# A change to a kernel

A Trainium2 kernel in Tile for eight cores. Each change is traced through the code before it is run; then its result is given, and at the end why.

## The inputs

From the reference program:

~~~python
kernel_name = 'mk_adj_resnorm_d4_adj_r2_96770b'
~~~

The reference program's inputs, by name, type and shape, before any split over the cores:

~~~text
x: bfloat16 [8, 1024, 256]
adj: bfloat16 [8, 1024, 1024]
L0_gnn_W: bfloat16 [256, 512]
L1_gnn_Wv: bfloat16 [256, 256]
L1_gnn_bv: bfloat16 [256]
L1_gnn_aw: bfloat16 [512, 1]
L1_gnn_ab: bfloat16 [1]
L1_gnn_Wk: bfloat16 [3, 256, 256]
L1_gnn_bk: bfloat16 [3, 256]
L2_gnn_W1: bfloat16 [256, 256]
L2_gnn_b1: bfloat16 [256]
L2_gnn_W2: bfloat16 [256, 256]
L2_gnn_b2: bfloat16 [256]
L2_gnn_W3: bfloat16 [256, 256]
L2_gnn_b3: bfloat16 [256]
L3_gnn_Wq: bfloat16 [256, 256]
L3_gnn_bq: bfloat16 [256]
L3_gnn_Wk: bfloat16 [256, 256]
L3_gnn_bk: bfloat16 [256]
L3_gnn_Wv: bfloat16 [256, 256]
L3_gnn_bv: bfloat16 [256]
L3_gnn_Wo: bfloat16 [256, 256]
L3_gnn_bo: bfloat16 [256]
~~~

## The kernel

This version passes the check below.

~~~python
from contextlib import ExitStack
from concourse import mybir, bass
from concourse.masks import make_identity
BF = mybir.dt.bfloat16
F32 = mybir.dt.float32
AF = mybir.ActivationFunctionType
ALU = mybir.AluOpType
N, F, NT, H, D = 1024, 256, 8, 8, 32
def input_shard_spec():
    ax = ("core_a", "core_b", "hbm")
    return {"x": (ax, None, None), "adj": (ax, None, None)}
def kernel(tc, ins, outs):
    nc = tc.nc
    out = outs[0]
    with tc.sbuf_pool(name="cst", bufs=1) as C, \
            tc.sbuf_pool(name="wrk", bufs=3) as W, \
            ExitStack() as ES:
        PG = ES.enter_context(tc.psum_pool(name="pg", bufs=1))
        def ps_s(dtype=F32):
            return PS.tile([128, 1024], dtype, name="pss", tag="S", bufs=2)
        def ps_t(shape, dtype=F32):
            return PS.tile(shape, dtype, name="pst", tag="T", bufs=3)
        def ps_o(shape, dtype=F32):
            return PS.tile(shape, dtype, name="pso", tag="O", bufs=1)
        nc.scalar.preload_act_table_set("natural_log_exp_and_others")
        A = C.tile([128, NT, N], BF, name="A")
        X0 = C.tile([128, NT, 258], BF, name="X0")
        W0 = C.tile([128, 2, 512], BF, name="W0")
        xsrc = ins["x"][0].rearrange("(t p) f -> p t f", p=128)
        nc.sync.dma_start(out=X0[:, 0:4, 0:256], in_=xsrc[:, 0:4])
        nc.scalar.dma_start(out=W0[:], in_=ins["L0_gnn_W"].rearrange("(t p) f -> p t f", p=128))
        nc.sync.dma_start(out=X0[:, 4:8, 0:256], in_=xsrc[:, 4:8])
        WV1 = C.tile([128, 2, 256], BF, name="WV1")
        AWB = C.tile([128, 512], BF, name="AWB")
        BVB = C.tile([128, 256], BF, name="BVB")
        ABB = C.tile([128, 1], BF, name="ABB")
        WK = C.tile([128, 2, 3, 256], BF, name="WK")
        BKB = C.tile([128, 3, 256], BF, name="BKB")
        W2 = C.tile([128, 3, 2, 256], BF, name="W2")
        B3 = C.tile([128, 256], BF, name="B3")
        WQT = C.tile([128, 4, 2, 256], BF, name="WQT")
        BO3 = C.tile([128, 256], BF, name="BO3")
        BR = C.tile([10, 128], BF, name="BR")
        nc.scalar.dma_start(out=WV1[:], in_=ins["L1_gnn_Wv"].rearrange("(t p) f -> p t f", p=128))
        nc.scalar.dma_start(out=AWB[:], in_=ins["L1_gnn_aw"].rearrange("f o -> o f").broadcast_to([128, 512]))
        nc.scalar.dma_start(out=BVB[:], in_=ins["L1_gnn_bv"].rearrange("(o f) -> o f", o=1).broadcast_to([128, 256]))
        nc.scalar.dma_start(out=ABB[:], in_=ins["L1_gnn_ab"].rearrange("(o f) -> o f", o=1).broadcast_to([128, 1]))
        AT = C.tile([128, NT, N], BF, name="AT")
        for i in range(NT):
            nc.sync.dma_start_transpose(out=AT[:, :, i * 128:(i + 1) * 128], in_=ins["adj"][0, i * 128:(i + 1) * 128, :])
        for k in range(3):
            nc.sync.dma_start(out=WK[:, :, k, :], in_=ins["L1_gnn_Wk"][k].rearrange("(t p) f -> p t f", p=128))
        for k in range(3):
            nc.sync.dma_start(out=BKB[:, k, :], in_=ins["L1_gnn_bk"][k:k + 1, :].broadcast_to([128, 256]))
        for k, nm in enumerate(["L2_gnn_W1", "L2_gnn_W2", "L2_gnn_W3"]):
            nc.sync.dma_start(out=W2[:, k], in_=ins[nm].rearrange("(t p) f -> p t f", p=128))
        for k, nm in enumerate(["L2_gnn_b1", "L2_gnn_b2", "L3_gnn_bq", "L3_gnn_bk", "L3_gnn_bv"]):
            nc.sync.dma_start(out=BR[2 * k:2 * k + 2, :], in_=ins[nm].rearrange("(t p) -> t p", t=2))
        for k, nm in enumerate(["L3_gnn_Wq", "L3_gnn_Wk", "L3_gnn_Wv", "L3_gnn_Wo"]):
            nc.sync.dma_start_transpose(out=WQT[:, k], in_=ins[nm][:, :])
        for tl, nm in [(B3, "L2_gnn_b3"), (BO3, "L3_gnn_bo")]:
            nc.sync.dma_start(out=tl[:], in_=ins[nm].rearrange("(o f) -> o f", o=1).broadcast_to([128, 256]))
        for i in range(NT):
            nc.sync.dma_start(out=A[:, i, :], in_=ins["adj"][0, i * 128:(i + 1) * 128, :])
        ONE = C.tile([128, 128], BF, name="ONE")
        nc.vector.memset(ONE[:], 1.0)
        ID = C.tile([128, 128], BF, name="ID")
        make_identity(nc, ID[:])
        E5 = C.tile([128, 1], F32, name="E5")
        nc.gpsimd.memset(E5[:], 1e-5)
        MH = C.tile([128, 2], F32, name="MH")
        nc.gpsimd.memset(MH[:], -0.5)
        LNE = C.tile([128, 1], F32, name="LNE")
        nc.gpsimd.memset(LNE[:], -27.631021115928547)
        ONE7 = C.tile([128, 128], BF, name="ONE7")
        nc.gpsimd.memset(ONE7[:], 1.0 / 128)
        nc.gpsimd.memset(X0[:, :, 256:257], 1.0)
        X1 = C.tile([128, NT, 258], BF, name="X1")
        nc.gpsimd.memset(X1[:, :, 256:257], 1.0)
        V = C.tile([128, NT, H, D + 1], BF, name="V")
        nc.gpsimd.memset(V[:, :, :, D:D + 1], 1.0)
        def copy(e, dst, src):
            if e == "v":
                nc.vector.tensor_copy(out=dst, in_=src)
            else:
                nc.scalar.copy(out=dst, in_=src)
        def stats(ys):
            mv = W.tile([128, 2, 2], F32, name="mv", bufs=6)
            st = W.tile([128, 2, 6], F32, name="st")
            for a, y in enumerate(ys):
                nc.vector.bn_stats(out=st[:, a, :], in_=y)
            for a in range(len(ys)):
                nc.vector.bn_aggr(out=mv[:, a, :], in_=st[:, a, :])
            return mv
        def rstd(mv, n=1):
            lv = W.tile([128, 2], F32, name="lv")
            rs = W.tile([128, 2], F32, name="rs", bufs=6)
            nc.scalar.activation(out=lv[:, 0:n], in_=mv[:, 0:n, 1], func=AF.Ln, bias=E5[:], scale=1.0)
            nc.scalar.activation(out=rs[:, 0:n], in_=lv[:, 0:n], func=AF.Exp, scale=-0.5)
            return rs
        def apply_v(dst, y, mv, rs, a):
            nc.vector.tensor_scalar(out=dst, in0=y, scalar1=mv[:, a, 0:1], scalar2=rs[:, a:a + 1], op0=ALU.subtract, op1=ALU.mult)
        def xT_tiles(xT, Xt, t0, n, e):
            pt = bank([128, 2, 256], BF)
            for a in range(n):
                for f in range(2):
                    nc.tensor.transpose(pt[:, f, a * 128:(a + 1) * 128], Xt[:, t0 + a, f * 128:(f + 1) * 128], ID[:])
            copy(e, xT[:, :, t0 * 128:(t0 + n) * 128], pt[:, :, 0:n * 128])
        PA, LN = {}, {}
        def bank(shape, dtype=F32, tag="B"):
            return PG.tile(shape, dtype, name="pg", tag=tag, bufs={"B": 5, "Q": 2}[tag])
        def agg(i, lhs, rhs, n, js=range(NT)):
            if i not in PA:
                PA[i] = bank([128, n])
            for j in js:
                nc.tensor.matmul(PA[i][:], lhsT=lhs[:, j, i * 128:(i + 1) * 128], rhs=rhs(j), start=(j == 0), stop=(j == NT - 1))
        def ln_a(p, src, Xres, fast=False):
            LN[p] = t = W.tile([128, 2, 256], BF, name="y2")
            if fast:
                nc.vector.scalar_tensor_tensor(out=t[:], in0=src[:], scalar=0.0, in1=Xres[:, 2 * p:2 * p + 2, 0:256], op0=ALU.max, op1=ALU.add)
            else:
                nc.scalar.activation(out=t[:], in_=src[:], func=AF.Relu)
        def ln_add(p, Xres):
            nc.vector.tensor_tensor(out=LN[p][:], in0=LN[p][:], in1=Xres[:, 2 * p:2 * p + 2, 0:256], op=ALU.add)
        def ln_st(p):
            t = LN[p]
            LN[p] = (t, stats([t[:, 0, :], t[:, 1, :]]))
        def ln_b(p, Xres):
            ln_add(p, Xres)
            ln_st(p)
        def ln_c(p):
            t, mv = LN[p]
            LN[p] = (t, mv, rstd(mv, 2))
        def ln_d(p, Xd):
            t, mv, rs = LN[p]
            for a in range(2):
                apply_v(Xd[:, 2 * p + a, 0:256], t[:, a, :], mv, rs, a)
        def heat(n):
            w = bank([128, 512])
            for _ in range(n):
                nc.tensor.matmul(w[:], lhsT=ONE[:], rhs=ONE[:].unsqueeze(1).broadcast_to([128, 4, 128]), start=True, stop=True)
        heat(11)
        R0 = C.tile([128, NT], F32, name="R0")
        DG = C.tile([128, NT], F32, name="DG")
        def deg0(i):
            nc.vector.tensor_scalar(out=DG[:, i:i + 1], in0=PA[i][:, 256:257], scalar1=1e-6, scalar2=None, op0=ALU.max)
            nc.vector.reciprocal(out=R0[:, i:i + 1], in_=DG[:, i:i + 1])
        PP, PT, PH1 = {}, {}, {}
        def scaled(i, r, e):
            if i % 2 == 0:
                PP[i // 2] = W.tile([128, 2, 256], BF, name="pp")
            dst = PP[i // 2][:, i % 2, :]
            if e == "a":
                nc.scalar.activation(out=dst, in_=PA[i][:, 0:256], func=AF.Copy, scale=r[:, i:i + 1])
            else:
                nc.vector.tensor_scalar(out=dst, in0=PA[i][:, 0:256], scalar1=r[:, i:i + 1], scalar2=None, op0=ALU.mult)
        def ppT(p, e):
            PT[p] = t = W.tile([128, 2, 256], BF, name="pT")
            xT_tiles(t, PP[p], 0, 2, e)
        WJI = C.tile([128, 2, 2], F32, name="WJI")
        CB = C.tile([128, 1], F32, name="CB")
        CB2 = C.tile([128, 2], F32, name="CB2")
        WJB = C.tile([128, 2, 2], BF, name="WJB")
        WIB = C.tile([128, 2, 128], BF, name="WIB")
        BKS = C.tile([128, 256], BF, name="BKS")
        def score_f(f):
            scr = W.tile([128, 256], F32, name="scr", bufs=1)
            for k in range(2):
                nc.vector.tensor_tensor_reduce(out=scr[:], in0=WV1[:, f, :], in1=AWB[:, k * 256:(k + 1) * 256],
                                               op0=ALU.mult, op1=ALU.add, scale=1.0, scalar=0.0, accum_out=WJI[:, f, k:k + 1])
        def score_c():
            scr = W.tile([128, 256], F32, name="scr", bufs=1)
            for k in range(2):
                nc.vector.tensor_tensor_reduce(out=scr[:], in0=BVB[:], in1=AWB[:, k * 256:(k + 1) * 256],
                                               op0=ALU.mult, op1=ALU.add, scale=1.0, scalar=0.0, accum_out=CB2[:, k:k + 1])
        def score_w():
            nc.vector.tensor_copy(out=WJB[:], in_=WJI[:])
            nc.vector.tensor_scalar(out=CB[:], in0=CB2[:, 0:1], scalar1=CB2[:, 1:2], scalar2=None, op0=ALU.add)
            for f in range(2):
                nc.vector.tensor_scalar(out=WIB[:, f, :], in0=ONE[:], scalar1=WJI[:, f, 1:2], scalar2=None, op0=ALU.mult)
            nc.vector.tensor_tensor(out=CB[:], in0=CB[:], in1=ABB[:], op=ALU.add)
            bks = W.tile([128, 256], F32, name="scr2", bufs=1)
            nc.gpsimd.tensor_tensor(out=bks[:], in0=BKB[:, 0, :], in1=BKB[:, 1, :], op=ALU.add)
            nc.gpsimd.tensor_tensor(out=BKS[:], in0=bks[:], in1=BKB[:, 2, :], op=ALU.add)
        MS = tc.manual_schedule(engines={mybir.EngineType.PE, mybir.EngineType.Activation, mybir.EngineType.DVE, mybir.EngineType.Pool})
        MS.__enter__()
        xT0 = C.tile([128, 2, N], BF, name="xT0", tag="xT", bufs=2)
        W0T = C.tile([128, 2, 2, 256], BF, name="W0T")
        xT1 = C.tile([128, 2, N], BF, name="xT1", tag="xT", bufs=2)
        for p in range(2):
            xT_tiles(xT0, X0, 2 * p, 2, "va"[p % 2])
        for f in range(2):
            pt = bank([128, 2, 256], BF)
            for q, hf in enumerate((0, 1)):
                for o in range(2):
                    nc.tensor.transpose(pt[:, q, o * 128:(o + 1) * 128], W0[:, o, hf * 256 + f * 128: hf * 256 + (f + 1) * 128], ID[:])
            copy("va"[f], W0T[:, f], pt[:])
        for p in range(2, 4):
            xT_tiles(xT0, X0, 2 * p, 2, "va"[p % 2])
        SJ = C.tile([128, NT], F32, name="SJ")
        ESJ = C.tile([128, NT], F32, name="ESJ")
        EPS = C.tile([128, NT], F32, name="EPS")
        SI = {}
        AL = C.tile([128, NT, N], BF, name="AL", tag="AE")
        psj = PG.tile([128, NT, 2], F32, name="psj", tag="O", bufs=1)
        def sj(p):
            for t in (2 * p, 2 * p + 1):
                for f in range(2):
                    nc.tensor.matmul(psj[:, t, :], lhsT=xT1[:, f, t * 128:(t + 1) * 128], rhs=WJB[:, f, :], start=(f == 0), stop=(f == 1))
        def sjc(lo, n):
            q = slice(lo, lo + n)
            nc.vector.tensor_scalar(out=SJ[:, q], in0=psj[:, q, 0], scalar1=CB[:], scalar2=None, op0=ALU.add)
            nc.scalar.activation(out=ESJ[:, q], in_=SJ[:, q], func=AF.Exp, scale=0.2)
        def eps():
            nc.scalar.activation(out=EPS[:], in_=psj[:, :, 1], func=AF.Exp, bias=LNE[:], scale=-0.2)
        def si(hf):
            SI[hf] = ps = bank([128, 512], tag="Q")
            for f in range(2):
                nc.tensor.matmul(ps[:], lhsT=WIB[:, f, :], rhs=xT1[:, f, hf * 512:(hf + 1) * 512], start=(f == 0), stop=(f == 1))
        EX = {}
        def alpha_e(j, hf):
            EX[j, hf] = e = W.tile([128, N], BF, name="e", tag="bw", bufs=8)[:, 0:512]
            nc.scalar.activation(out=e, in_=SI[hf][:], func=AF.Exp, bias=SJ[:, j:j + 1], scale=0.8)
        def alpha_s(js, hf):
            for j in js:
                nc.vector.tensor_scalar(out=EX[j, hf], in0=EX[j, hf], scalar1=ESJ[:, j:j + 1], scalar2=None, op0=ALU.max)
        def alpha_t(js, hf, pool=()):
            cs = slice(hf * 512, (hf + 1) * 512)
            for j in js:
                eng = nc.gpsimd if j in pool else nc.vector
                eng.tensor_tensor(out=AL[:, j, cs], in0=EX[j, hf], in1=AT[:, j, cs], op=ALU.mult)
        def alpha_m(js, hf, pool=()):
            alpha_s(js, hf)
            alpha_t(js, hf, pool)
        x0r = lambda j: X0[:, j, 0:257]
        def s2(i):
            agg(i, AT, x0r, 257)
            deg0(i)
            scaled(i, R0, "a")
        PH0 = {}
        def h0x(p, a):
            t = 2 * p + a
            for f in range(2):
                nc.tensor.matmul(PH0[p][:, a, :], lhsT=xT0[:, f, t * 128:(t + 1) * 128], rhs=W0T[:, f, 0, :], start=(f == 0), stop=False)
        def h0_pre(p):
            PH0[p] = bank([128, 2, 256])
            h0x(p, 0)
        def h0(p, fast=False):
            if p not in PH0:
                h0_pre(p)
            ph = PH0[p]
            for a in range(2):
                if a == 1:
                    h0x(p, 1)
                for f in range(2):
                    nc.tensor.matmul(ph[:, a, :], lhsT=PT[p][:, f, a * 128:(a + 1) * 128], rhs=W0T[:, f, 1, :], start=False, stop=(f == 1))
            ln_a(p, ph, X0, fast)
        s2(0)
        score_f(0)
        s2(1)
        score_f(1)
        s2(2)
        ppT(0, "v")
        score_c()
        s2(3)
        h0(0)
        score_w()
        s2(4)
        ln_b(0, X0)
        ppT(1, "v")
        s2(5)
        ln_c(0)
        h0(1)
        ln_d(0, X1)
        s2(6)
        ln_b(1, X0)
        xT_tiles(xT1, X1, 0, 2, "a")
        ppT(2, "v")
        ln_c(1)
        s2(7)
        ln_d(1, X1)
        sj(0)
        h0(2)
        ppT(3, "v")
        xT_tiles(xT1, X1, 2, 2, "v")
        ln_add(2, X0)
        sj(1)
        si(0)
        sjc(0, 4)
        ln_st(2)
        alpha_e(0, 0)
        h0(3, True)
        ln_c(2)
        alpha_e(1, 0)
        alpha_e(2, 0)
        ln_d(2, X1)
        ln_st(3)
        heat(4)
        xT_tiles(xT1, X1, 4, 2, "v")
        alpha_e(3, 0)
        ln_c(3)
        heat(1)
        sj(2)
        alpha_m((0, 1), 0, (0, 1))
        ln_d(3, X1)
        sjc(4, 2)
        alpha_e(4, 0)
        heat(1)
        xT_tiles(xT1, X1, 6, 2, "v")
        alpha_e(5, 0)
        alpha_s((2, 3), 0)
        sj(3)
        si(1)
        sjc(6, 2)
        alpha_t((2, 3), 0)
        alpha_e(6, 0)
        alpha_e(7, 0)
        alpha_m((4, 5), 0, (5,))
        eps()
        alpha_m((6, 7), 0)
        RD = C.tile([128, NT], F32, name="RD")
        P1T = C.tile([128, 2, N], BF, name="P1T", tag="ev6")
        Y = C.tile([128, NT, 256], BF, name="Y", tag="ev0")
        PA.clear()
        def rd(p):
            for i in (2 * p, 2 * p + 1):
                nc.vector.tensor_tensor(out=DG[:, i:i + 1], in0=PA[i][:, 256:257], in1=EPS[:, i:i + 1], op=ALU.add)
            nc.vector.reciprocal(out=RD[:, 2 * p:2 * p + 2], in_=DG[:, 2 * p:2 * p + 2])
        def mid1(p):
            rd(p)
            nc.vector.tensor_scalar(out=Y[:, 2 * p, :], in0=PA[2 * p][:, 0:256], scalar1=RD[:, 2 * p:2 * p + 1], scalar2=None, op0=ALU.mult)
            nc.scalar.activation(out=Y[:, 2 * p + 1, :], in_=PA[2 * p + 1][:, 0:256], func=AF.Copy, scale=RD[:, 2 * p + 1:2 * p + 2])
        x1r = lambda j: X1[:, j, 0:257]
        lo, hi = range(4), range(4, 8)
        for i in range(4):
            agg(i, AL, x1r, 257, lo)
        for j in range(4):
            alpha_e(j, 1)
        alpha_m((0, 1), 1)
        for i in range(4):
            agg(i, AL, x1r, 257, hi)
        for j in range(4, 8):
            alpha_e(j, 1)
        alpha_m((2, 3), 1, (3,))
        mid1(0)
        alpha_m((4, 5), 1, (5,))
        mid1(1)
        alpha_m((6, 7), 1)
        for i in range(4, 8):
            agg(i, AL, x1r, 257, lo)
        xT_tiles(P1T, Y, 0, 2, "a")
        xT_tiles(P1T, Y, 2, 2, "v")
        for i in range(4, 8):
            agg(i, AL, x1r, 257, hi)
        mid1(2)
        mid1(3)
        X2 = C.tile([128, NT, F], BF, name="X2", tag="ev1")
        xT2 = C.tile([128, 2, N], BF, name="xT2", tag="xT", bufs=2)
        SP = [C.tile([128, NT, 256], BF, name=f"sp{k}", tag=("ev3", "ev4", "ev3")[k]) for k in range(2)]
        def support(hT, k, p, e="av"):
            ps = bank([128, 2, 256])
            for a in range(2):
                t = 2 * p + a
                for f in range(2):
                    nc.tensor.matmul(ps[:, a, :], lhsT=hT[:, f, t * 128:(t + 1) * 128], rhs=W2[:, k, f, :], start=(f == 0), stop=(f == 1))
            copy(e[p % 2], SP[k][:, 2 * p:2 * p + 2, :], ps[:])
        PA.clear()
        yr = lambda j: Y[:, j, :]
        for i in range(4):
            agg(i, AL, yr, 256, lo)
        for i in range(4):
            agg(i, AL, yr, 256, hi)
        def h1_pre(p):
            PH1[p] = ph = bank([128, 2, 256], tag="Q")
            nc.tensor.matmul(ph[:], lhsT=ONE7[:], rhs=BKS[:].unsqueeze(1).broadcast_to([128, 2, 256]), start=True, stop=False)
            for a in range(2):
                t = 2 * p + a
                for k, src in enumerate((xT1, P1T)):
                    for f in range(2):
                        nc.tensor.matmul(ph[:, a, :], lhsT=src[:, f, t * 128:(t + 1) * 128], rhs=WK[:, f, k, :], start=False, stop=False)
        def h1(p, fast=False):
            for a in range(2):
                for f in range(2):
                    nc.tensor.matmul(PH1[p][:, a, :], lhsT=PT[p][:, f, a * 128:(a + 1) * 128], rhs=WK[:, f, 2, :], start=False, stop=(a == 1 and f == 1))
            ln_a(p, PH1[p], X1, fast)
        PH = {}
        def hid(k, nh, hb, ms):
            if (k, nh, hb) not in PH:
                PH[k, nh, hb] = bank([128, 512], tag="BQ"[nh])
            for m in ms:
                nc.tensor.matmul(PH[k, nh, hb][:], lhsT=SP[k][:, m, hb * 128:(hb + 1) * 128], rhs=AT[:, m, nh * 512:(nh + 1) * 512],
                                 start=(m == 0), stop=(m == NT - 1))
        def act(k, nh, hb):
            dst = HT[k][:, hb, nh * 512:(nh + 1) * 512]
            src = PH[k, nh, hb][:]
            b = BT[:, 2 * k + hb:2 * k + hb + 1]
            if hb == 0:
                nc.vector.tensor_scalar(out=dst, in0=src, scalar1=b, scalar2=0.0, op0=ALU.add, op1=ALU.max)
            else:
                nc.scalar.activation(out=dst, in_=src, func=AF.Relu, bias=b, scale=1.0)
        HT = {}
        R = range
        def hid_pair(p):
            for nh in R(2):
                for hb in R(2):
                    hid(0, nh, hb, (2 * p, 2 * p + 1))
        for i in range(4):
            scaled(i, RD, "av"[i % 2])
        agg(4, AL, yr, 256)
        ppT(0, "a")
        h1_pre(0)
        agg(5, AL, yr, 256)
        h1(0)
        ppT(1, "v")
        ln_b(0, X1)
        scaled(4, RD, "a")
        scaled(5, RD, "v")
        h1_pre(1)
        ln_c(0)
        xT_tiles(P1T, Y, 4, 2, "a")
        xT_tiles(P1T, Y, 6, 2, "v")
        agg(6, AL, yr, 256)
        h1(1)
        ln_d(0, X2)
        ppT(2, "a")
        ln_b(1, X1)
        h1_pre(2)
        ln_c(1)
        agg(7, AL, yr, 256)
        scaled(6, RD, "a")
        scaled(7, RD, "v")
        h1(2)
        ln_d(1, X2)
        xT_tiles(xT2, X2, 0, 2, "a")
        ln_b(2, X1)
        h1_pre(3)
        ppT(3, "v")
        ln_c(2)
        support(xT2, 0, 0, "aa")
        xT_tiles(xT2, X2, 2, 2, "v")
        h1(3, True)
        ln_st(3)
        ln_d(2, X2)
        support(xT2, 0, 1, "aa")
        hid_pair(0)
        ln_c(3)
        xT_tiles(xT2, X2, 4, 2, "a")
        ln_d(3, X2)
        xT_tiles(xT2, X2, 6, 2, "v")
        hid_pair(1)
        support(xT2, 0, 2, "aa")
        support(xT2, 0, 3, "vv")
        hid_pair(2)
        pb = PG.tile([128, 10], BF, name="pb", tag="O", bufs=1)
        nc.tensor.transpose(pb[:], BR[:], ID[0:10, 0:10])
        BT = C.tile([128, 10], F32, name="BT")
        nc.scalar.copy(out=BT[:], in_=pb[:])
        BVL = C.tile([128, 2, 128], BF, name="BVL")
        for f in range(2):
            nc.vector.tensor_scalar(out=BVL[:, f, :], in0=ONE[:], scalar1=BT[:, 8 + f:9 + f], scalar2=None, op0=ALU.mult)
        HT[0] = C.tile([128, 2, N], BF, name="hT0", tag="xT", bufs=2)
        for nh in R(2):
            for hb in R(2):
                hid(0, nh, hb, R(6, 8))
                act(0, nh, hb)
        BTS = C.tile([128, 2], F32, name="BTS")
        nc.vector.tensor_scalar(out=BTS[:], in0=BT[:, 4:6], scalar1=2.0 * (D ** -0.5), scalar2=None, op0=ALU.mult)
        support(HT[0], 1, 0)
        support(HT[0], 1, 1)
        support(HT[0], 1, 2)
        support(HT[0], 1, 3)
        SP.append(C.tile([128, NT, 256], BF, name="sp2", tag="ev3"))
        HT[1] = C.tile([128, 2, N], BF, name="hT1", tag="xT", bufs=2)
        for hb in R(2):
            hid(1, 0, hb, R(4))
        for hb in R(2):
            hid(1, 0, hb, R(4, 8))
            act(1, 0, hb)
        hid(1, 1, 0, R(8))
        act(1, 1, 0)
        hid(1, 1, 1, R(4))
        support(HT[1], 2, 0)
        support(HT[1], 2, 1)
        hid(1, 1, 1, R(4, 8))
        act(1, 1, 1)
        pbo = bank([128, 256])
        for f in range(2):
            nc.tensor.matmul(pbo[:], lhsT=BVL[:, f, :], rhs=WQT[:, 3, f, :], start=(f == 0), stop=(f == 1))
        nc.vector.tensor_tensor(out=BO3[:], in0=pbo[:], in1=BO3[:], op=ALU.add)
        X3 = C.tile([128, NT, F], BF, name="X3", tag="X03")
        xT3 = C.tile([128, 2, N], BF, name="xT3", tag="xT", bufs=2)
        PA.clear()
        for i in R(NT):
            nc.gpsimd.tensor_tensor(out=X2[:, i, :], in0=X2[:, i, :], in1=B3[:], op=ALU.add)
        def agg2(i, js):
            if i not in PA:
                PA[i] = bank([128, 256])
            if 0 in js:
                nc.tensor.matmul(PA[i][:], lhsT=ID[:], rhs=X2[:, i, :], start=True, stop=False)
            for j in js:
                nc.tensor.matmul(PA[i][:], lhsT=AT[:, j, i * 128:(i + 1) * 128], rhs=SP[2][:, j, :], start=False, stop=(j == NT - 1))
        def pa2(i):
            return PA[i][:]
        def post2(*ts):
            mv = stats([pa2(t) for t in ts])
            LN[ts[0], 2] = (mv, rstd(mv, len(ts)))
        def apply2(*ts):
            mv, rs = LN[ts[0], 2]
            for a, t in enumerate(ts):
                apply_v(X3[:, t, :], pa2(t), mv, rs, a)
        agg2(0, R(4)), agg2(1, R(4))
        support(HT[1], 2, 2)
        support(HT[1], 2, 3)
        agg2(2, R(4)), agg2(3, R(4))
        agg2(0, R(4, 8)), agg2(1, R(4, 8))
        post2(0, 1)
        agg2(2, R(4, 8)), agg2(3, R(4, 8))
        post2(2, 3)
        apply2(0, 1)
        agg2(4, R(8)), agg2(5, R(8))
        apply2(2, 3)
        xT_tiles(xT3, X3, 0, 2, "a")
        post2(4, 5)
        agg2(6, R(8))
        xT_tiles(xT3, X3, 2, 2, "a")
        apply2(4, 5)
        post2(6)
        agg2(7, R(8))
        QT = C.tile([128, 2, N], BF, name="QT")
        KT = C.tile([128, 2, N], BF, name="KT")
        SC = 2.0 * (D ** -0.5)
        KT2 = C.tile([64, H, 512], BF, name="KT2", tag="XWK")
        QT2 = C.tile([64, H, N], BF, name="QT2", tag="AE")
        OH = C.tile([128, 4, 128], BF, name="OH")
        ohc = C.tile([128, 4], F32, name="ohc")
        nc.gpsimd.tensor_tensor(out=ohc[:], in0=ID[:, 64:68], in1=ID[:, 96:100], op=ALU.add)
        for h in range(4):
            nc.gpsimd.tensor_scalar(out=OH[:, h, :], in0=ONE[:], scalar1=ohc[:, h:h + 1], scalar2=None, op0=ALU.mult)
        PQ = [bank]
        def proj(k, ob, nh, e):
            p = PQ[0]([128, 512])
            cs = slice(nh * 512, (nh + 1) * 512)
            for f in range(2):
                nc.tensor.matmul(p[:], lhsT=WQT[:, k, f, ob * 128:(ob + 1) * 128], rhs=xT3[:, f, cs], start=(f == 0), stop=(f == 1))
            if e == "a":
                nc.scalar.activation(out=(QT, KT)[k][:, ob, cs], in_=p[:], func=AF.Identity,
                                     bias=BTS[:, ob:ob + 1] if k == 0 else BT[:, 6 + ob:7 + ob], scale=SC if k == 0 else 1.0)
            else:
                nc.vector.tensor_scalar(out=(QT, KT)[k][:, ob, cs], in0=p[:], scalar1=BT[:, 4 + 2 * k + ob:5 + 2 * k + ob],
                                        scalar2=SC if k == 0 else 1.0, op0=ALU.add, op1=ALU.mult)
        def vproj(t):
            p = PQ[0]([128, 256])
            for f in range(2):
                nc.tensor.matmul(p[:], lhsT=xT3[:, f, t * 128:(t + 1) * 128], rhs=WQT[:, 2, f, :], start=(f == 0), stop=(f == 1))
            copy("a", V[:, t, :, 0:D], p[:].rearrange("p (h d) -> p h d", h=H))
        def dup_k(a):
            for c in range(2):
                nc.sync.dma_start(out=KT2[32 * c:32 * c + 32].rearrange("p (g a) n -> p g a n", a=4)[:, :, a, :], in_=KT[32 * a:32 * a + 32, :, c * 512:(c + 1) * 512])
        def dup_q(a, nh):
            for c in range(2):
                nc.sync.dma_start(out=QT2[32 * c:32 * c + 32, :, nh * 512:(nh + 1) * 512].rearrange("p (g a) n -> p g a n", a=4)[:, :, a, :],
                                  in_=QT[32 * a:32 * a + 32, :, nh * 512:(nh + 1) * 512])
        proj(1, 0, 0, "a")
        post2(7)
        apply2(6)
        proj(0, 0, 0, "a")
        xT_tiles(xT3, X3, 4, 2, "v")
        proj(1, 1, 0, "a")
        vproj(0)
        apply2(7)
        vproj(1)
        vproj(2)
        xT_tiles(xT3, X3, 6, 2, "v")
        vproj(3)
        proj(1, 0, 1, "a")
        vproj(4)
        vproj(5)
        heat(2)
        ES.close()
        PS = ES.enter_context(tc.psum_pool(name="ps", bufs=1, reuse_waits="tile"))
        PQ[0] = lambda shape: PS.tile(shape, F32, name="pst", tag="T", bufs=3)
        OB = ps_o([128, 512])
        NU = NT * H
        NG = NU // 4
        DLY = 6
        SM, MG, MT, PO, PTS, CX, CT, YS, LNS, MB, TT, RZ, ST = {}, {}, {}, {}, {}, {}, {}, {}, {}, {}, {}, {}, {}
        for k in range(3):
            MB[k] = C.tile([128, 128], BF, name=f"mb{k}")
            nc.gpsimd.memset(MB[k][:], 0.0)
        EV = [C.tile([128, 8, F], BF, name=f"ev{i}", tag=f"ev{i}") for i in range(NT)]
        MN = [C.tile([128, F], BF, name=f"mn{i}") for i in range(NT)]
        with tc.collective(replica_groups=[list(range(8))], shared_outs=[e[:] for e in EV], sems=8) as cc:
            def qk(u):
                i, h = divmod(u, H)
                S = ps_s()
                SM[u] = S
                for c in range(2):
                    if i == 0:
                        b = 32 * (h % 4)
                        nc.tensor.matmul(S[:, c * 512:(c + 1) * 512], lhsT=QT[b:b + 32, h // 4, 0:128], rhs=KT[b:b + 32, h // 4, c * 512:(c + 1) * 512], start=True, stop=True)
                    else:
                        nc.tensor.matmul(S[:, c * 512:(c + 1) * 512], lhsT=QT2[32 * c:32 * c + 32, h, i * 128:(i + 1) * 128],
                                         rhs=KT2[32 * c:32 * c + 32, h, :], start=True, stop=True)
            def direct(u):
                return u // 4 == NG - 1
            def ttr(u):
                i, h = divmod(u, H)
                S = SM[u]
                g = u // 4
                if u % 4 == 0:
                    MG[g] = W.tile([128, 4], F32, name="mg", bufs=3)
                sm = W.tile([128, N], BF, name="sm", tag="bw", bufs=8)
                m = MG[g][:, u % 4:u % 4 + 1]
                nc.vector.tensor_tensor_reduce(out=sm[:], in0=S[:], in1=A[:, i, :], op0=ALU.mult, op1=ALU.max, scale=1.0, scalar=-3.0e38, accum_out=m)
                SM[u] = sm
                if not direct(u) and u % 4 == 3:
                    mb = MB[g % 3]
                    nc.gpsimd.tensor_scalar(out=mb[:].rearrange("p (c k) -> p c k", c=4)[:, 2:4, 0:4], in0=MG[g][:].unsqueeze(1).broadcast_to([128, 2, 4]),
                                            scalar1=-1.0, scalar2=None, op0=ALU.mult)
            def mtrans(g):
                pt = OB[:, 264:328].bitcast(BF)
                nc.tensor.transpose(pt, MB[g % 3][:], ID[:])
                mt = W.tile([128, 128], BF, name="mt", bufs=2)
                nc.scalar.copy(out=mt[64:128, :], in_=pt[64:128, :])
                MT[g] = mt
            def shift(u, c, start):
                g, h = divmod(u, 4)
                p0 = 64 + 32 * c
                nc.tensor.matmul(TT[u, c][:], lhsT=OH[p0:p0 + 32, h, :], rhs=MT[g][p0:p0 + 32, :].unsqueeze(1).broadcast_to([32, 4, 128]), start=start, stop=not start)
            def tr(u, c, start, stop):
                for k in range(4):
                    kt = 4 * c + k
                    nc.tensor.matmul(TT[u, c][:, k, :], lhsT=SM[u][:, kt * 128:(kt + 1) * 128], rhs=ID[:], start=start and k == 0, stop=stop and k == 3)
            def ex(u, c):
                if c == 0:
                    PTS[u] = W.tile([128, NT, 128], BF, name="PT", bufs=4)
                nc.scalar.activation(out=PTS[u][:, 4 * c:4 * c + 4, :], in_=TT[u, c][:], func=AF.Exp)
            def av(u):
                i, h = divmod(u, H)
                if h == 0:
                    PO[i] = OB[:, 0:264].rearrange("p (h d) -> p h d", h=H)
                for kt in range(NT):
                    nc.tensor.matmul(PO[i][:, h, :], lhsT=PTS[u][:, kt, :], rhs=V[:, kt, h, :], start=(kt == 0), stop=(kt == NT - 1))
            def sub_max(g, ks):
                for k in ks:
                    t = SM[4 * g + k]
                    nc.vector.tensor_scalar(out=t[:], in0=t[:], scalar1=MG[g][:, k:k + 1], scalar2=None, op0=ALU.subtract)
            def fin_h(i, h0, n):
                hs, rz = slice(h0, h0 + n), RZ[i][1]
                nc.vector.reciprocal(out=rz[:, hs], in_=PO[i][:, hs, D])
                nc.vector.tensor_tensor(out=CX[i][:, hs, :], in0=PO[i][:, hs, 0:D], in1=rz[:, hs].unsqueeze(2).broadcast_to([128, n, D]), op=ALU.mult)
            def fin_o(i, f, first):
                if first:
                    YS[i] = ps_s()[:, 0:256]
                    nc.tensor.matmul(YS[i], lhsT=ID[:], rhs=X3[:, i, :], start=True, stop=False)
                nc.tensor.matmul(YS[i], lhsT=CT[i][:, f, :], rhs=WQT[:, 3, f, :], start=False, stop=(f == 1))
            def fin_a(i):
                CX[i] = cx = W.tile([128, H, D], BF, name="cx", bufs=2)
                RZ[i] = (None, W.tile([128, H], F32, name="rz", bufs=2))
                if i == NT - 2:
                    fin_h(i, 0, 8)
                else:
                    cz = W.tile([128, H, D + 1], F32, name="cz", bufs=1)
                    nc.scalar.copy(out=cz[:], in_=PO[i])
                    RZ[i] = (cz, RZ[i][1])
            def fin_r(i):
                cz, rz = RZ[i]
                nc.vector.reciprocal(out=rz[:], in_=cz[:, :, D])
                nc.gpsimd.tensor_tensor(out=CX[i][:], in0=cz[:, :, 0:D], in1=rz[:].unsqueeze(2).broadcast_to([128, H, D]), op=ALU.mult)
            def fin_b(i, fs=(0, 1)):
                cxf = CX[i][:].rearrange("p h d -> p (h d)")
                pc = OB[:, 328:456].bitcast(BF).rearrange("p (f n) -> p f n", f=2)
                if 0 in fs:
                    CT[i] = W.tile([128, 2, 128], BF, name="cT", bufs=2)
                for f in fs:
                    nc.tensor.transpose(pc[:, f, :], cxf[:, f * 128:(f + 1) * 128], ID[:])
                fr = slice(fs[0], fs[-1] + 1)
                copy("v" if i >= NT - 2 else "a", CT[i][:, fr, :], pc[:, fr, :])
            def fin_c_half(i, hf):
                pp = OB[:, 264:392]
                for f in range(2):
                    nc.tensor.matmul(pp, lhsT=CT[i][:, f, :], rhs=WQT[:, 3, f, hf * 128:(hf + 1) * 128], start=(f == 0), stop=(f == 1))
                if hf == 0:
                    YS[i] = W.tile([128, 256], F32, name="y", bufs=2)
                yh = YS[i][:, hf * 128:(hf + 1) * 128]
                nc.scalar.copy(out=yh, in_=pp)
                nc.gpsimd.tensor_tensor(out=yh, in0=yh, in1=X3[:, i, hf * 128:(hf + 1) * 128], op=ALU.add)
            def fin_s(i, part):
                y = YS[i]
                if part < 2:
                    if part == 0:
                        ST[i] = W.tile([128, 2, 6], F32, name="st1")
                    nc.vector.bn_stats(out=ST[i][:, part, :], in_=y[:, part * 128:(part + 1) * 128])
                    return
                mv = W.tile([128, 2], F32, name="mv1")
                ve = W.tile([128, 1], F32, name="ve1")
                rs = W.tile([128, 2], F32, name="rs1")
                nc.vector.bn_aggr(out=mv[:], in_=ST[i][:])
                if i == NT - 1:
                    rs = rstd(mv[:].unsqueeze(1))
                else:
                    nc.gpsimd.tensor_scalar(out=ve[:], in0=mv[:, 1:2], scalar1=1e-5, scalar2=None, op0=ALU.add)
                    nc.gpsimd.tensor_tensor(out=rs[:, 0:1], in0=ve[:], in1=MH[:, 0:1], op=ALU.pow)
                LNS[i] = (y, mv, rs)
            def fin_d(i):
                y, mv, rs = LNS[i]
                eng = nc.vector if i >= NT - 2 else nc.gpsimd
                eng.tensor_scalar(out=MN[i][:], in0=y[:], scalar1=mv[:, 0:1], scalar2=rs[:, 0:1], op0=ALU.subtract, op1=ALU.mult)
                cc.remote_dma_broadcast_einops(EV[i][:], MN[i][:], remote_sem=cc.sems[i], repeat="R p f -> S p R f")
                cc.wait_inc(cc.sems[i], 16, acquire=[EV[i][:]])
                nc.sync.dma_start(out=out[:, i * 128:(i + 1) * 128, :].rearrange("r p f -> p r f"), in_=EV[i][:])
            def hot(n):
                w = ps_t([128, 512])
                for _ in range(n):
                    nc.tensor.matmul(w[:], lhsT=ONE7[:], rhs=AT[:, 0, 0:512], start=True, stop=True)
            ramp = {0: [lambda: proj(1, 1, 1, "a")], 1: [lambda: proj(0, 1, 0, "a")], 2: [lambda: vproj(6), lambda: hot(1)], 3: [lambda: vproj(7), lambda: hot(1)],
                    4: [lambda: proj(0, 0, 1, "a")], 5: [lambda: proj(0, 1, 1, "a")]}
            for s in range(NU + 8):
                u = s - DLY
                w = u - 2
                has = 0 <= u < NU
                t = (s - 8) // 8 - 1
                if 0 <= t < NT - 1:
                    if s % 8 == 0:
                        fin_a(t)
                if 0 <= t < NT - 2:
                    if s % 8 == 3:
                        fin_b(t)
                    elif s % 8 == 4:
                        fin_c_half(t, 0)
                    elif s % 8 == 6:
                        fin_c_half(t, 1)
                if s == NU:
                    sub_max(NG - 1, (0,))
                    fin_s(NT - 3, 1)
                    fin_s(NT - 3, 2)
                    fin_d(NT - 3)
                elif s == NU + 1:
                    fin_b(NT - 2)
                    sub_max(NG - 1, (1, 2, 3))
                elif s == NU + 3:
                    fin_o(NT - 2, 0, True)
                    fin_o(NT - 2, 1, False)
                    for k in range(3):
                        fin_s(NT - 2, k)
                elif s == NU + 5:
                    fin_d(NT - 2)
                elif s == NU + 6:
                    fin_b(NT - 1, (0,))
                elif s == NU + 7:
                    fin_o(NT - 1, 0, True)
                if s % 4 == 1 and 0 <= (s - 5) // 4 < NG - 1:
                    mtrans((s - 5) // 4)
                if s < NU:
                    qk(s)
                    ttr(s)
                late = s >= NU
                if late and u - 1 < NU and not direct(u - 1):
                    shift(u - 1, 1, False)
                if has:
                    TT[u, 0] = ps_t([128, 4, 128])
                    if not direct(u):
                        shift(u, 0, True)
                if 0 <= u - 1 < NU:
                    if not late and not direct(u - 1):
                        shift(u - 1, 1, False)
                    ex(u - 1, 1)
                if has:
                    tr(u, 0, direct(u), True)
                    ex(u, 0)
                    TT[u, 1] = ps_t([128, 4, 128])
                    tr(u, 1, True, direct(u))
                if s in ramp:
                    for f in ramp[s]:
                        f()
                if s == 1:
                    for a in range(4):
                        dup_k(a)
                        dup_q(a, 0)
                if s == 5:
                    for a in range(4):
                        dup_q(a, 1)
                if 2 <= s < 2 + NT:
                    i = s - 2
                    nc.gpsimd.tensor_tensor(out=X3[:, i, :], in0=X3[:, i, :], in1=BO3[:], op=ALU.add)
                if 0 <= t < NT - 2:
                    if s % 8 == 1:
                        fin_r(t)
                    elif s % 8 == 6:
                        fin_s(t, 0)
                if 0 <= t - 1 < NT - 3:
                    if s % 8 == 1:
                        fin_s(t - 1, 1)
                    elif s % 8 == 3:
                        fin_s(t - 1, 2)
                        fin_d(t - 1)
                if s >= NU:
                    w -= 1
                if 0 <= w < NU and s != NU and s < NU + 8:
                    av(w)
                if s == NU + 7:
                    w = NU - 1
                    av(w)
                i = NT - 1
                if w == NU - 5:
                    CX[i] = W.tile([128, H, D], BF, name="cx", bufs=2)
                    RZ[i] = (None, W.tile([128, H], F32, name="rz", bufs=2))
                    fin_h(i, 0, 4)
                if w == NU - 1:
                    fin_h(i, 4, 4)
                    fin_b(i, (1,))
                    fin_o(i, 1, False)
                    for k in range(3):
                        fin_s(i, k)
                    fin_d(i)
        MS.__exit__(None, None, None)
~~~

## The check

Each version is built for the chip and then run in the instruction-level simulator with its race detector on. The run must end, and the outputs must be finite and agree with the reference within bounds. A version can fail by a data race, a semaphore race, a deadlock, NaN or inf, wrong values, a read of memory that it has not written, or a refusal by the build. The simulator fills memory that was never written with NaN and refuses most reads of bytes that still belong to an earlier tile. Tile gives a tile its slot at its first write; tiles of one tag take their slots in the order in which the code first writes them, while other ready work may be reordered; a deadlock over slots is found when the kernel is built.

## Change 1, to the kernel above

~~~diff
--- before.py
+++ after.py
@@ -28,7 +28,6 @@
         W0 = C.tile([128, 2, 512], BF, name="W0")
         xsrc = ins["x"][0].rearrange("(t p) f -> p t f", p=128)
         nc.sync.dma_start(out=X0[:, 0:4, 0:256], in_=xsrc[:, 0:4])
-        nc.scalar.dma_start(out=W0[:], in_=ins["L0_gnn_W"].rearrange("(t p) f -> p t f", p=128))
         nc.sync.dma_start(out=X0[:, 4:8, 0:256], in_=xsrc[:, 4:8])
         WV1 = C.tile([128, 2, 256], BF, name="WV1")
         AWB = C.tile([128, 512], BF, name="AWB")
@@ -41,13 +40,16 @@
         WQT = C.tile([128, 4, 2, 256], BF, name="WQT")
         BO3 = C.tile([128, 256], BF, name="BO3")
         BR = C.tile([10, 128], BF, name="BR")
-        nc.scalar.dma_start(out=WV1[:], in_=ins["L1_gnn_Wv"].rearrange("(t p) f -> p t f", p=128))
-        nc.scalar.dma_start(out=AWB[:], in_=ins["L1_gnn_aw"].rearrange("f o -> o f").broadcast_to([128, 512]))
-        nc.scalar.dma_start(out=BVB[:], in_=ins["L1_gnn_bv"].rearrange("(o f) -> o f", o=1).broadcast_to([128, 256]))
-        nc.scalar.dma_start(out=ABB[:], in_=ins["L1_gnn_ab"].rearrange("(o f) -> o f", o=1).broadcast_to([128, 1]))
         AT = C.tile([128, NT, N], BF, name="AT")
         for i in range(NT):
             nc.sync.dma_start_transpose(out=AT[:, :, i * 128:(i + 1) * 128], in_=ins["adj"][0, i * 128:(i + 1) * 128, :])
+            if i == 0:
+                nc.sync.dma_start(out=W0[:], in_=ins["L0_gnn_W"].rearrange("(t p) f -> p t f", p=128))
+            elif i == 2:
+                nc.sync.dma_start(out=WV1[:], in_=ins["L1_gnn_Wv"].rearrange("(t p) f -> p t f", p=128))
+                nc.sync.dma_start(out=AWB[:], in_=ins["L1_gnn_aw"].rearrange("f o -> o f").broadcast_to([128, 512]))
+                nc.sync.dma_start(out=BVB[:], in_=ins["L1_gnn_bv"].rearrange("(o f) -> o f", o=1).broadcast_to([128, 256]))
+                nc.sync.dma_start(out=ABB[:], in_=ins["L1_gnn_ab"].rearrange("(o f) -> o f", o=1).broadcast_to([128, 1]))
         for k in range(3):
             nc.sync.dma_start(out=WK[:, :, k, :], in_=ins["L1_gnn_Wk"][k].rearrange("(t p) f -> p t f", p=128))
         for k in range(3):
@@ -187,16 +189,15 @@
         xT0 = C.tile([128, 2, N], BF, name="xT0", tag="xT", bufs=2)
         W0T = C.tile([128, 2, 2, 256], BF, name="W0T")
         xT1 = C.tile([128, 2, N], BF, name="xT1", tag="xT", bufs=2)
-        for p in range(2):
+        for p in range(4):
             xT_tiles(xT0, X0, 2 * p, 2, "va"[p % 2])
-        for f in range(2):
-            pt = bank([128, 2, 256], BF)
-            for q, hf in enumerate((0, 1)):
-                for o in range(2):
-                    nc.tensor.transpose(pt[:, q, o * 128:(o + 1) * 128], W0[:, o, hf * 256 + f * 128: hf * 256 + (f + 1) * 128], ID[:])
-            copy("va"[f], W0T[:, f], pt[:])
-        for p in range(2, 4):
-            xT_tiles(xT0, X0, 2 * p, 2, "va"[p % 2])
+        def w0_t():
+            for f in range(2):
+                pt = bank([128, 2, 256], BF)
+                for q, hf in enumerate((0, 1)):
+                    for o in range(2):
+                        nc.tensor.transpose(pt[:, q, o * 128:(o + 1) * 128], W0[:, o, hf * 256 + f * 128: hf * 256 + (f + 1) * 128], ID[:])
+                copy("va"[f], W0T[:, f], pt[:])
         SJ = C.tile([128, NT], F32, name="SJ")
         ESJ = C.tile([128, NT], F32, name="ESJ")
         EPS = C.tile([128, NT], F32, name="EPS")
@@ -256,14 +257,15 @@
                     nc.tensor.matmul(ph[:, a, :], lhsT=PT[p][:, f, a * 128:(a + 1) * 128], rhs=W0T[:, f, 1, :], start=False, stop=(f == 1))
             ln_a(p, ph, X0, fast)
         s2(0)
-        score_f(0)
+        w0_t()
         s2(1)
-        score_f(1)
         s2(2)
         ppT(0, "v")
-        score_c()
+        score_f(0)
         s2(3)
         h0(0)
+        score_f(1)
+        score_c()
         score_w()
         s2(4)
         ln_b(0, X0)
@@ -355,7 +357,7 @@
         mid1(2)
         mid1(3)
         X2 = C.tile([128, NT, F], BF, name="X2", tag="ev1")
-        xT2 = C.tile([128, 2, N], BF, name="xT2", tag="xT", bufs=2)
+        AXT = C.tile([128, 2, N], BF, name="AXT", tag="xT", bufs=2)
         SP = [C.tile([128, NT, 256], BF, name=f"sp{k}", tag=("ev3", "ev4", "ev3")[k]) for k in range(2)]
         def support(hT, k, p, e="av"):
             ps = bank([128, 2, 256])
@@ -400,10 +402,17 @@
                 nc.scalar.activation(out=dst, in_=src, func=AF.Relu, bias=b, scale=1.0)
         HT = {}
         R = range
-        def hid_pair(p):
+        PX = {}
+        def ax(f, nh, ms):
+            if (f, nh) not in PX:
+                PX[f, nh] = bank([128, 512], tag="BQ"[nh])
+            for m in ms:
+                nc.tensor.matmul(PX[f, nh][:], lhsT=X2[:, m, f * 128:(f + 1) * 128], rhs=AT[:, m, nh * 512:(nh + 1) * 512],
+                                 start=(m == 0), stop=(m == NT - 1))
+        def ax_pair(p):
             for nh in R(2):
-                for hb in R(2):
-                    hid(0, nh, hb, (2 * p, 2 * p + 1))
+                for f in R(2):
+                    ax(f, nh, (2 * p, 2 * p + 1))
         for i in range(4):
             scaled(i, RD, "av"[i % 2])
         agg(4, AL, yr, 256)
@@ -431,37 +440,38 @@
         scaled(7, RD, "v")
         h1(2)
         ln_d(1, X2)
-        xT_tiles(xT2, X2, 0, 2, "a")
         ln_b(2, X1)
         h1_pre(3)
         ppT(3, "v")
         ln_c(2)
-        support(xT2, 0, 0, "aa")
-        xT_tiles(xT2, X2, 2, 2, "v")
+        ax(0, 0, R(2))
+        ax(1, 0, R(2))
         h1(3, True)
         ln_st(3)
+        ax(0, 1, R(2))
+        ax(1, 1, R(2))
         ln_d(2, X2)
-        support(xT2, 0, 1, "aa")
-        hid_pair(0)
+        ax_pair(1)
         ln_c(3)
-        xT_tiles(xT2, X2, 4, 2, "a")
-        ln_d(3, X2)
-        xT_tiles(xT2, X2, 6, 2, "v")
-        hid_pair(1)
-        support(xT2, 0, 2, "aa")
-        support(xT2, 0, 3, "vv")
-        hid_pair(2)
         pb = PG.tile([128, 10], BF, name="pb", tag="O", bufs=1)
         nc.tensor.transpose(pb[:], BR[:], ID[0:10, 0:10])
         BT = C.tile([128, 10], F32, name="BT")
         nc.scalar.copy(out=BT[:], in_=pb[:])
+        ln_d(3, X2)
+        ax_pair(2)
         BVL = C.tile([128, 2, 128], BF, name="BVL")
         for f in range(2):
             nc.vector.tensor_scalar(out=BVL[:, f, :], in0=ONE[:], scalar1=BT[:, 8 + f:9 + f], scalar2=None, op0=ALU.mult)
         HT[0] = C.tile([128, 2, N], BF, name="hT0", tag="xT", bufs=2)
         for nh in R(2):
+            for f in R(2):
+                ax(f, nh, R(6, 8))
+                copy("va"[f], AXT[:, f, nh * 512:(nh + 1) * 512], PX[f, nh][:])
+        for nh in R(2):
             for hb in R(2):
-                hid(0, nh, hb, R(6, 8))
+                PH[0, nh, hb] = ph = bank([128, 512])
+                for f in R(2):
+                    nc.tensor.matmul(ph[:], lhsT=W2[:, 0, f, hb * 128:(hb + 1) * 128], rhs=AXT[:, f, nh * 512:(nh + 1) * 512], start=(f == 0), stop=(f == 1))
                 act(0, nh, hb)
         BTS = C.tile([128, 2], F32, name="BTS")
         nc.vector.tensor_scalar(out=BTS[:], in0=BT[:, 4:6], scalar1=2.0 * (D ** -0.5), scalar2=None, op0=ALU.mult)
@@ -495,19 +505,23 @@
         def agg2(i, js):
             if i not in PA:
                 PA[i] = bank([128, 256])
-            if 0 in js:
+            if 0 in js and i >= 4:
                 nc.tensor.matmul(PA[i][:], lhsT=ID[:], rhs=X2[:, i, :], start=True, stop=False)
             for j in js:
-                nc.tensor.matmul(PA[i][:], lhsT=AT[:, j, i * 128:(i + 1) * 128], rhs=SP[2][:, j, :], start=False, stop=(j == NT - 1))
-        def pa2(i):
-            return PA[i][:]
+                nc.tensor.matmul(PA[i][:], lhsT=AT[:, j, i * 128:(i + 1) * 128], rhs=SP[2][:, j, :], start=(i < 4 and j == 0), stop=(j == NT - 1))
+        Y2 = {}
         def post2(*ts):
-            mv = stats([pa2(t) for t in ts])
+            for t in ts:
+                Y2[t] = PA[t][:]
+                if t < 4:
+                    Y2[t] = W.tile([128, 256], BF, name="y3", bufs=4)[:]
+                    nc.vector.tensor_tensor(out=Y2[t], in0=PA[t][:], in1=X2[:, t, :], op=ALU.add)
+            mv = stats([Y2[t] for t in ts])
             LN[ts[0], 2] = (mv, rstd(mv, len(ts)))
         def apply2(*ts):
             mv, rs = LN[ts[0], 2]
             for a, t in enumerate(ts):
-                apply_v(X3[:, t, :], pa2(t), mv, rs, a)
+                apply_v(X3[:, t, :], Y2[t], mv, rs, a)
         agg2(0, R(4)), agg2(1, R(4))
         support(HT[1], 2, 2)
         support(HT[1], 2, 3)
@@ -724,11 +738,11 @@
                     if s % 8 == 0:
                         fin_a(t)
                 if 0 <= t < NT - 2:
-                    if s % 8 == 3:
+                    if s % 8 == 4:
                         fin_b(t)
-                    elif s % 8 == 4:
+                    elif s % 8 == 6:
                         fin_c_half(t, 0)
-                    elif s % 8 == 6:
+                    elif s % 8 == 7:
                         fin_c_half(t, 1)
                 if s == NU:
                     sub_max(NG - 1, (0,))
@@ -786,12 +800,12 @@
                 if 0 <= t < NT - 2:
                     if s % 8 == 1:
                         fin_r(t)
-                    elif s % 8 == 6:
+                    elif s % 8 == 7:
                         fin_s(t, 0)
                 if 0 <= t - 1 < NT - 3:
-                    if s % 8 == 1:
+                    if s % 8 == 4:
                         fin_s(t - 1, 1)
-                    elif s % 8 == 3:
+                    elif s % 8 == 5:
                         fin_s(t - 1, 2)
                         fin_d(t - 1)
                 if s >= NU:
~~~

### Trace

1. Hunks in order.
 - Loads of W0, WV1, AWB, BVB and ABB move from the scalar queue to the sync queue, between the AT transposes.
 - All four X0 transposes run first; the W0 transposes become `w0_t()`, called after `s2(0)`. They use tag B and W0T.
 - `score_f(0)`, `score_f(1)` and `score_c()` move later. They touch WJI, CB2 and scr.
 - xT2 is replaced by AXT in tag xT, and `support(xT2, 0, ...)` goes away, so sp0 loses its writer.
 - `ax`/`ax_pair` add PX banks, tags B (nh=0) and Q (nh=1); the hidden product becomes W2 times AXT. pb/BT moves up.
 - `agg2` drops the identity matmul for i<4. `post2` adds X2 on DVE into y3 (4 buffers).
 - The fin_b, fin_c_half and fin_s/fin_d phases shift.

2. Loads. Does any reader come before its writer? W0 is first read in `w0_t`, and AWB, WV1, BVB and ABB in the score functions, all later in the code than the DMAs. They are plain DMAs. The Trainium skill's page "DMA: Bandwidth & Descriptors" says that a transpose next to ordinary DMAs needs nothing, and every transposing DMA stays on sync, one stream. Shapes are unchanged.

3. W0T and banks. Tag B order: heat, four xT0 tiles, PA[0], two w0 tiles, PA[1], PA[2], ppT(0). With five slots, PA[0] takes heat's bank, the w0 tiles take the first two xT0 banks (freed by copies issued earlier), PA[1] and PA[2] take the next two, and ppT(0) needs PA[0] freed. That is done by `deg0(0)` and the `scaled(0)` copy, both earlier in DVE and ACT order. W0T is written on DVE and ACT before `h0(0)`, its first reader. No cycle.

4. Scores. `score_w()` reads WJI and CB2, and stands after `score_f(0)`, `score_f(1)` and `score_c()`. After `score_w()`, WJB is first read in `sj(0)`, WIB in `si(0)`, CB in `sjc(0, 4)`, BKS in `h1_pre(0)`: all later.

5. Is the algebra of `ax` right? AT[p, m, n] holds adj[n, m*128+p]. With lhsT=X2[:, m, f block], the output is row f, column n: the sum over m of X2[m,f]*adj[n,m], that is (A X2) transposed. Then lhsT=W2[:, 0, f, hb block] and rhs=AXT[:, f, ...] sum over f, giving (A X2 W1) transposed, which is what `hid(0, ...)` gave. `act(0, nh, hb)` reads PH[0, nh, hb], which the new line assigns, and BT, written earlier.

6. X2 coverage. `ax(0, 0, R(2))` reads X2 tiles 0 and 1, written by `ln_d(0, X2)`. `ax_pair(1)` reads 2 and 3, after `ln_d(1, X2)`. `ax_pair(2)` reads 4 and 5, after `ln_d(2, X2)`. The last loop reads 6 and 7, after `ln_d(3, X2)`. Each (f, nh) gets m=0..7 once: start at m=0, stop at 7. Every PX is a full bank by itself (512 fp32), so no other group's start clears its bits.

7. Could Q deadlock? The first `ax(0, 1, ...)` needs one Q slot. The two Q tiles before it are PH1[2], freed by the Relu of `ln_a(2, ...)`, and PH1[3], freed by the fast DVE op in `h1(3, True)`. Both precede the Q calls. If `ax(0, 1, ...)` stood before `h1(3)`, only PH1[2] would be free, but the code puts both after it.
 In B, PX(0,0) and PX(1,0) hold two of five until their copies; between them and the copies no other B tile is taken (pb is tag O, whose earlier tile psj was last read by `eps()`). Then four PH tiles follow, each read by its `act` at once.

8. Tag xT, two slots, in first-write order: xT0, xT1, AXT, hT0, hT1, xT3. `HT[0] = C.tile(...)` is called before AXT is written, but the slot goes by first write. AXT replaces xT0, last read in `h0(3, True)`. hT0 replaces xT1, last read in `h1_pre(3)`. hT1 replaces AXT, last read in the W2 matmuls, before `act(1, 0, 0)`. xT3 replaces hT0, last read in `support(HT[0], 1, 3)`. All releases come earlier in the code.

9. sp0 is never written now. Is it read? `SP[0]` is read only in `hid` with k=0, and no such call remains; it is written only in `support` with k=0, also gone. A tile without a first write takes no slot, so sp2 takes ev3 freely.

10. `agg2`. For i<4 the first matmul has `start=(i < 4 and j == 0)`, true only in the R(4) call; the R(4, 8) call continues the sum in the same bank. For i>=4 the identity matmul starts and the others have start False. `post2` then adds X2[:, t, :] for t<4, so both paths include X2+B3, since the Pool add of B3 is issued before. That Pool add overwrites X2 in place after the `ax` reads in program order, and Tile tracks that write against both the PE reads and the new DVE reads. The DVE add has one PSUM input (PA) and one SBUF input, writing bf16 to SBUF: legal.
 y3 has four tiles for t=0..3 in four slots. `stats` and `apply2` both take Y2[t], which is set for every t in `post2` before its `apply2`: (0,1), (2,3), (4,5), 6, 7. Growth is 2 KiB; listed tiles come to about 192 KiB against the roughly 208 KiB that the Trainium skill's page "SBUF" gives as usable.

11. Tail phases, with s=8(t+2)+r. New order: fin_a r=0, fin_r 1, fin_b 4, halves 6 and 7, `fin_s(t, 0)` 7, then in the next block part 1 at 4, part 2 and fin_d at 5.
 First, t=0: s=16, 17, 20, 22, 23, 23, 28, 29. At s=23 the second half is issued before `fin_s(0, 0)`, which reads columns 0:128 written at 22. Part 1 reads columns written at 23. Good.
 Last, t=5: s=56..63; `fin_c_half(5, 1)` and `fin_s(5, 0)` at 63, then `s == NU` runs parts 1, 2 and fin_d(5) at 64. t-1=4 ends at s=61, so the send order 0..5 holds.

12. Does OB suffer? mtrans writes 264:328 at r=1 and r=5, pc is 328:456 at r=4, pp is 264:392 at r=6 and 7. Each is copied out on ACT right after it is written: pc into CT at r=4, before pp covers 328:392; mt at r=5, before pp covers 264:328. A start in this bank clears bits of other groups, as the page "PSUM" warns, but each av group of eight matmuls and each fin_c pair is contiguous in PE order, so no open group is cut. PO data in 0:264 is not touched.

13. Buffers of the tail. y has 2: y(t+2) is first written at its r=6, while y(t) is last read by fin_d(t) at r=5 of block t+1. cT has 2, and CT(t) is read until r=7. cx(t) is read at r=4, st1 has 3. Every release precedes the need.

14. Weighing: no fault was found. The riskiest new access is the DVE read of X2 in `post2` after the Pool update in place; it is closed by `X2[:, i, :]` being added to B3 earlier in the code, with the dependency on one tile. The Q allocation of PX after `h1(3, True)` is next, closed by its place after that call. The forecast is that the version passes.

Verdict before the run: it passes the check (chance of passing: 88 in 100).

### Result

The version passed the check.

## Why change 1 passed

A near version deadlocked:

~~~text
concourse.bass_interp.DeadlockException: Deadlock detected!
Tile pg_953 (needed by I-954, InstMatmult from kernel.py::410) is waiting for a slot of tag 'Q' of pool 'pg' (bufs=2); all of that tag's slots are held by pg_923, pg_950.
If the tiles on a line above must be live at the same time, raise bufs= for their tag or give some of them another tag.
Core 0, ins I-955, InstMatmult from kernel.py::410 deadlocked waiting for instruction I-954, InstMatmult from kernel.py::410 to start in instruction I-955
Core 0, ins I-956, InstMatmult from kernel.py::386 deadlocked waiting for instruction I-955, InstMatmult from kernel.py::410 to start in instruction I-956
[cut]
~~~

From that version to this one:

~~~diff
--- before.py
+++ after.py
@@ -445,7 +445,10 @@
         ppT(3, "v")
         ln_c(2)
-        ax_pair(0)
+        ax(0, 0, R(2))
+        ax(1, 0, R(2))
         h1(3, True)
         ln_st(3)
+        ax(0, 1, R(2))
+        ax(1, 1, R(2))
         ln_d(2, X2)
         ax_pair(1)
~~~

The place easiest to break is tag Q, two slots in `bank`. `h1_pre(2)` and `h1_pre(3)` put PH1[2] and PH1[3] there; `h1(2)` frees the first through `ln_a`. PH1[3] is freed only after the matmuls of `h1(3, True)` have filled it and the DVE op of its fast `ln_a` has read it. PX[0, 1] and PX[1, 1] are Q tiles that stay live until the copies into AXT.

In the near version `ax_pair(0)` stood before `h1(3, True)`. PX[0, 1] could take PH1[2]'s slot; PX[1, 1] then needed PH1[3]'s, while the matmuls that lead to its release stood behind it in the manually scheduled PE order. The message fits: I-954 wants pg_953 in tag Q, held by pg_923 and pg_950, and I-956, from another line, waits behind I-955. Likely pg_923 is PH1[3], pg_950 is PX[0, 1], pg_953 is PX[1, 1] and I-956 belongs to `h1`.

This version keeps only the B-tag calls `ax(0, 0, R(2))` and `ax(1, 0, R(2))` ahead, and puts `ax(0, 1, R(2))` and `ax(1, 1, R(2))` after `h1(3, True)`. The deciding rule, from the code and the message: a slot's release must not depend on work queued behind the instruction that needs the slot.

On a chip. No chip run of this version is shown, and a pass in the simulator leaves that open.

The trace in hindsight. The forecast was right. Step 7 decided it: both Q predecessors are released by `ln_a(2, ...)` and by the fast DVE op in `h1(3, True)`, ahead of the Q calls. It also foresaw the near failure, that with the order reversed "only PH1[2] would be free"; the near run's message agrees. Step 3's bank-by-bank assignment rests on a guess about which free slot Tile picks, since the allocator is not printed; the build now settles that no slot cycle exists there. Recounting step 10's tiles gives roughly 191 KiB, in line with its figure. The pass also settles, for the simulator only, the X2 update in place, the absent sp0 writer and the shifted OB phases.

To carry over. When a manually scheduled change adds long-lived PSUM tiles to a small tag, list the tag's tiles in first-write order and check, where all of the tag's slots are held, that what releases at least one of the holders does not sit behind the new tile's first matmul on the same engine.
